# Layer 0 of a two-layer GNN kernel: per-round destination-row windows now gathered by GpSimd, q-block loads issued from ScalarE

A Trainium2 kernel in raw Bass, reviewed for correctness before it was run.

## The reference

~~~python
import numpy as np
import jax
import jax.numpy as jnp
def _softmax(x, axis=-1):
    return jax.nn.softmax(x, axis=axis)
def _gelu(x):
    return jax.nn.gelu(x, approximate=True)
def _silu(x):
    return jax.nn.silu(x)
def _sigmoid(x):
    return jax.nn.sigmoid(x)
def _layernorm(x, axis=-1, eps=1e-05):
    m = jnp.mean(x, axis=axis, keepdims=True)
    v = jnp.var(x, axis=axis, keepdims=True)
    return (x - m) / jnp.sqrt(v + eps)
def _scatter_add(tgt, idx, src, axis=0):
    return tgt.at[idx].add(src)
def _segment_sum(src, seg, n):
    return jax.ops.segment_sum(src, seg, n)
kernel_name = 'mk_gnn_resnorm_d2_gnn_r8_0cd9f9'
def setup_inputs(seed: int=0):
    np.random.seed(seed)
    _w = jnp.asarray
    def _rec_inputs():
        import jax
        import jax.numpy as jnp
        _gk = jax.random.key(seed)
        x = -0.0003713 + 1 * jax.random.normal(jax.random.fold_in(_gk, 1), (12500, 128), jnp.float32)
        src = jax.random.randint(jax.random.fold_in(_gk, 2), (400000,), 0, 12500, jnp.int32)
        dst = jax.random.randint(jax.random.fold_in(_gk, 3), (400000,), 0, 12500, jnp.int32)
        _o = jnp.argsort(dst, stable=True)
        src = src[_o]
        dst = dst[_o]
        edge_attr_64 = 0.000135552 + 1.00015 * jax.random.normal(jax.random.fold_in(_gk, 12), (400000, 64), jnp.float32)
        edge_weight = jax.random.uniform(jax.random.fold_in(_gk, 14), (400000,), jnp.float32, 0.0, 999.998)
        node_vec = jax.random.uniform(jax.random.fold_in(_gk, 15), (12500,), jnp.float32, 0.0, 999.994)
        return (x, src, dst, edge_attr_64, edge_weight, node_vec)
    x, src, dst, edge_attr_64, edge_weight, node_vec = _rec_inputs()
    def _L0_gnn_setup():
        import jax, jax.numpy as jnp
        import numpy as np
        import math
        N = 12500
        E = 100000
        IN = 128
        OUT = 128
        MSG = 64
        TDIM = 32
        HEADS = 2
        CH = OUT // HEADS
        EDGE_DIM = MSG + TDIM
        key = jax.random.key(seed)
        ks = jax.random.split(key, 16)
        s = 1.0 / math.sqrt(IN)
        se = 1.0 / math.sqrt(EDGE_DIM)
        return {'x': jax.random.normal(ks[0], (N, IN), jnp.float32), 'last_update': jax.random.uniform(ks[1], (N,), jnp.float32, 0.0, 1000.0), 't': jax.random.uniform(ks[2], (E,), jnp.float32, 0.0, 1000.0), 'msg': jax.random.normal(ks[3], (E, MSG), jnp.float32), 'edge_index': jax.random.randint(ks[4], (2, E), 0, N, jnp.int32), 'time_w': jax.random.normal(ks[5], (TDIM,), jnp.float32), 'time_b': jax.random.normal(ks[6], (TDIM,), jnp.float32) * 0.1, 'Wq': jax.random.normal(ks[7], (IN, OUT), jnp.float32) * s, 'bq': jnp.zeros((OUT,), jnp.float32), 'Wk': jax.random.normal(ks[8], (IN, OUT), jnp.float32) * s, 'bk': jnp.zeros((OUT,), jnp.float32), 'Wv': jax.random.normal(ks[9], (IN, OUT), jnp.float32) * s, 'bv': jnp.zeros((OUT,), jnp.float32), 'We': jax.random.normal(ks[10], (EDGE_DIM, OUT), jnp.float32) * se, 'Wskip': jax.random.normal(ks[11], (IN, OUT), jnp.float32) * s, 'bskip': jnp.zeros((OUT,), jnp.float32)}
    _L0_gnn_all = _L0_gnn_setup()
    _L0_gnn_in = {k: v for k, v in _L0_gnn_all.items() if k in ('time_w', 'time_b', 'Wq', 'bq', 'Wk', 'bk', 'Wv', 'bv', 'We', 'Wskip', 'bskip')}
    del _L0_gnn_all
    def _L1_gnn_setup():
        import jax, jax.numpy as jnp
        import numpy as np
        N_NODES = 12500
        N_EDGES = 200000
        C_IN = 128
        C_OUT = 128
        key = jax.random.key(seed)
        k1, k2, k3, k4, k5, k6 = jax.random.split(key, 6)
        x = jax.random.normal(k1, (N_NODES, C_IN), dtype=jnp.float32)
        rows = jax.random.randint(k2, (N_EDGES,), 0, N_NODES, dtype=jnp.int32)
        cols = jax.random.randint(k3, (N_EDGES,), 0, N_NODES, dtype=jnp.int32)
        vals = jax.random.normal(k4, (N_EDGES,), dtype=jnp.float32)
        W = jax.random.normal(k5, (C_OUT, C_IN), dtype=jnp.float32) / np.sqrt(C_IN)
        b = jax.random.normal(k6, (C_OUT,), dtype=jnp.float32) * 0.01
        return {'x': x, 'rows': rows, 'cols': cols, 'vals': vals, 'W': W, 'b': b}
    _L1_gnn_all = _L1_gnn_setup()
    _L1_gnn_in = {k: v for k, v in _L1_gnn_all.items() if k in ('W', 'b')}
    del _L1_gnn_all
    return {'x': x, 'src': src, 'dst': dst, 'edge_attr_64': edge_attr_64, 'edge_weight': edge_weight, 'node_vec': node_vec, 'L0_gnn_time_w': _L0_gnn_in['time_w'], 'L0_gnn_time_b': _L0_gnn_in['time_b'], 'L0_gnn_Wq': _L0_gnn_in['Wq'], 'L0_gnn_bq': _L0_gnn_in['bq'], 'L0_gnn_Wk': _L0_gnn_in['Wk'], 'L0_gnn_bk': _L0_gnn_in['bk'], 'L0_gnn_Wv': _L0_gnn_in['Wv'], 'L0_gnn_bv': _L0_gnn_in['bv'], 'L0_gnn_We': _L0_gnn_in['We'], 'L0_gnn_Wskip': _L0_gnn_in['Wskip'], 'L0_gnn_bskip': _L0_gnn_in['bskip'], 'L1_gnn_W': _L1_gnn_in['W'], 'L1_gnn_b': _L1_gnn_in['b']}
def reference(x, src, dst, edge_attr_64, edge_weight, node_vec, L0_gnn_time_w, L0_gnn_time_b, L0_gnn_Wq, L0_gnn_bq, L0_gnn_Wk, L0_gnn_bk, L0_gnn_Wv, L0_gnn_bv, L0_gnn_We, L0_gnn_Wskip, L0_gnn_bskip, L1_gnn_W, L1_gnn_b):
    import jax
    import jax.numpy as jnp
    def _L0_gnn_ref(x, last_update, t, msg, edge_index, time_w, time_b, Wq, bq, Wk, bk, Wv, bv, We, Wskip, bskip):
        import jax, jax.numpy as jnp
        import numpy as np
        import math
        N = 12500
        E = 100000
        IN = 128
        OUT = 128
        MSG = 64
        TDIM = 32
        HEADS = 2
        CH = OUT // HEADS
        EDGE_DIM = MSG + TDIM
        src = edge_index[0]
        dst = edge_index[1]
        rel_t = last_update[src] - t
        rel_t_enc = jnp.cos(rel_t[:, None] * time_w[None, :] + time_b)
        edge_attr = jnp.concatenate([rel_t_enc, msg], axis=-1)
        q_all = x @ Wq + bq
        k_all = x @ Wk + bk
        v_all = x @ Wv + bv
        q = q_all[dst].reshape(-1, HEADS, CH)
        k = k_all[src].reshape(-1, HEADS, CH)
        v = v_all[src].reshape(-1, HEADS, CH)
        e = (edge_attr @ We).reshape(-1, HEADS, CH)
        k = k + e
        alpha = jnp.sum(q * k, axis=-1) / math.sqrt(CH)
        m = jax.ops.segment_max(alpha, dst, num_segments=N)
        m = jnp.where(jnp.isfinite(m), m, 0.0)
        ex = jnp.exp(alpha - m[dst])
        denom = jax.ops.segment_sum(ex, dst, num_segments=N)
        a = ex / (denom[dst] + 1e-16)
        out_e = (v + e) * a[:, :, None]
        out = jax.ops.segment_sum(out_e.reshape(-1, HEADS * CH), dst, num_segments=N)
        out = out + x @ Wskip + bskip
        return out
    def _L1_gnn_ref(x, rows, cols, vals, W, b):
        import jax, jax.numpy as jnp
        import numpy as np
        N_NODES = 12500
        N_EDGES = 200000
        C_IN = 128
        C_OUT = 128
        gathered = vals[:, None] * x[cols]
        agg = jax.ops.segment_sum(gathered, rows, num_segments=N_NODES)
        return jnp.einsum('nc,oc->no', agg, W) + b
    edge_index = jnp.stack([src, dst])
    x = _layernorm(x + _L0_gnn_ref(x, node_vec, edge_weight, edge_attr_64, edge_index, L0_gnn_time_w, L0_gnn_time_b, L0_gnn_Wq, L0_gnn_bq, L0_gnn_Wk, L0_gnn_bk, L0_gnn_Wv, L0_gnn_bv, L0_gnn_We, L0_gnn_Wskip, L0_gnn_bskip), axis=-1)
    x = _layernorm(x + _L1_gnn_ref(x, src, dst, edge_weight, L1_gnn_W, L1_gnn_b), axis=-1)
    return x
_drawn_inputs = setup_inputs
def setup_inputs(seed=0):
    import zlib
    import numpy as np
    out = dict(_drawn_inputs(seed))
    spreads = {'L0_gnn_bq': (0.0, 0.1),
     'L0_gnn_bk': (0.0, 0.8),
     'L0_gnn_bv': (0.0, 0.1),
     'L0_gnn_bskip': (0.0, 0.1)}
    factors = {'L0_gnn_time_b': 3.594, 'L1_gnn_b': 8.0}
    for name, (base, spread) in spreads.items():
        noise = np.random.default_rng([zlib.crc32(name.encode()), seed]).standard_normal(out[name].shape)
        drawn = base * np.exp(spread * noise) if base else spread * noise
        out[name] = jnp.asarray(drawn.astype(out[name].dtype))
    for name, factor in factors.items():
        out[name] = (out[name] * factor).astype(out[name].dtype)
    return out
~~~

## The kernel before

This version passed the check below.

Parts that the change does not touch are left out, as marked.

~~~python
from contextlib import ExitStack
import numpy as np
import concourse.bass as bass
from concourse import mybir
F32 = mybir.dt.float32
I32 = mybir.dt.int32
BF16 = mybir.dt.bfloat16
ALU = mybir.AluOpType
ACT = mybir.ActivationFunctionType
AX = mybir.AxisListType
P = 128
G = 4
UNROLL0, UNROLL1 = 16, 8
ROUND = 8
BATCH = 2
BIG = 1e30
MAGIC = 12582912.0
FAR = 2.0 ** 100
PI = float(np.pi)
SEGMENT = 3
PI_BELOW = float(np.nextafter(np.float32(PI), np.float32(0)))
def turns_of(begin, per, loops, tiles, blocks):
# ... lines 23 to 31 left out
def build(nc, x, src, dst, attr, weight, node_vec, time_w, time_b, Wq, bq, Wk, bk, Wv, bv, We, Wskip, bskip, W1, b1, out):
    N, C = x.shape
    E, MSG = attr.shape
    TD = time_w.shape[0]
    HEADS, CH = 2, C // 2
    KV = 2 * C + 1
    NB = -(-N // P)
    NPAD = NB * P
    TAIL = N - (NB - 1) * P
    TILES = E // P
    ST = -(-TILES // G)
    STEPS = -(-(ST + NB - 1) // UNROLL0) * UNROLL0
    STEPS1 = -(-(TILES + NB - 1) // (G * UNROLL1)) * UNROLL1
    GROUPS = STEPS - NB + 1
    ROWS = ROUND * 2
    PAIRS = STEPS1 * G
    BEGIN = 26
    PER = SEGMENT * UNROLL1
    TURNS = turns_of(BEGIN, PER, STEPS1 // UNROLL1, TILES, NB)
    NT_R = len(TURNS)
    SEGS = TURNS[-1][2] + TURNS[-1][3]
    ENDS = BEGIN + -(-SEGS // PER)
    CHUNK = G * UNROLL1
    NCHUNKS = STEPS1 // UNROLL1 + 2
    RING1, MT, BR = 4, 6, 3
    TAKEN = 16 * (STEPS // ROUND)
    LOADED = 32 * (STEPS // 8)
    BINS = 112
    COLS = -(-max(GROUPS * G, PAIRS - NB + 1, -(-TILES // 8) * 8) // 8) * 8
    NT = TILES // P
    TREST = TILES - NT * P
    HB = CH + 1
    FB = 7
# ... lines 65 to 67 left out
    with ctx:
        def sb(name, shape, dt=F32):
            return ctx.enter_context(nc.sbuf_tensor(name, shape, dt))
        def sem(name):
            return ctx.enter_context(nc.semaphore(name))
        def sems(name, n):
            return [sem(f"{name}{i}") for i in range(n)]
        q_d = nc.dram_tensor("q_scratch", (NPAD, C), F32).ap()
        kv_d = nc.dram_tensor("kv_scratch", (NPAD, KV), F32).ap()
        xs_d = nc.dram_tensor("xskip_scratch", (NPAD, C), F32).ap()
        TRASH = (TILES + 1) * P
        msg_d = nc.dram_tensor("message_scratch", (TRASH + RING1 * G * P, C + 1), F32).ap()
        msg_pairs = msg_d.rearrange("(r a) c -> r a c", a=2)
        blk_d = nc.dram_tensor("block_scratch", ((PAIRS + CHUNK) * P,), BF16).ap()
        tables_d = nc.dram_tensor("tables_scratch", (P, CHUNK * NCHUNKS, 4), F32).ap()
        walk_d = nc.dram_tensor("walk_scratch", (STEPS, 4), I32).ap()
        nodes_d = nc.dram_tensor("nodes_scratch", (1 + GROUPS * G * P,), F32).ap()
        icol_i = sb("icol_i", [P, 1], I32)
        irow = sb("irow", [P, P])
        icol = sb("icol", [P, 1])
        ident = sb("ident", [P, P])
        ones = sb("ones", [P, P])
        zero = sb("zero", [P, 1])
        eps = sb("eps", [P, 1])
        We1 = sb("We1", [TD + MSG, C])
        wrow = sb("wrow", [P, TD])
# ... lines 94 to 105 left out
        VS = 2 * ROUND
        QS = 4
# ... lines 108 to 124 left out
        WALK = 4
# ... lines 126 to 132 left out
        KS = 8
# ... lines 134 to 145 left out
        featT = featT_all[0:TD + MSG, :, :]
        rel = sb("rel", [P, 2, BATCH * G])
        kve_all = sb("kve", [P, KS * G * C + 4])
        kve_flat = kve_all[:, :]
        kR = kve_all[:, 0:2 * G * C].rearrange("p (s g c) -> p s g c", s=2, g=G)
        node_row_of = kve_all[:, 2 * G * C:2 * G * C + QS * G * P].rearrange("p (s e) -> p s e", s=QS)
        drow = kve_all[0:ROWS, 6 * G * C:6 * G * C + 2 * (G * P + 1)].rearrange("p (k e) -> p k e", k=2)
        pen = oh_all[0:ROWS, QS * G * P:QS * G * P + G * P + 1]
        gap, pm, ms = (oh_all[0:ROWS, (QS + j) * G * P + 1:(QS + j + 1) * G * P + 1] for j in (1, 2, 3))
        rel0 = sb("rel0", [P, 2, ROUND, G])
        alpha = sb("alpha", [P, 2, G, ROUND, HEADS])
        shifted = sb("shifted", [P, G * ROWS])
        weights = sb("weights", [P, 2, G, ROUND, HEADS])
        walk_all = kve_flat[0:1, 0:STEPS * WALK].bitcast(I32).rearrange("p (s a) -> p s a", a=WALK)
        small = sb("small", [P, 4, ROWS])
        run = sb("run", [P, 2 * ROUND + 1, HEADS])
        run_col = sb("run_col", [ROWS, 1])
        run_junk = sb("run_junk", [ROWS, ROWS])
        drop = sb("drop", [P, ROWS])
# ... lines 165 to 173 left out
        RING_T = 8 * CHUNK
# ... lines 175 to 209 left out
        RAW = (NT + 1) * P
# ... lines 211 to 213 left out
        NODE = 4 * C + 1
        node_row = kv_flat[:, 8 * C:8 * C + 2 * FB * NODE].rearrange("p (k j c) -> p k j c", k=2, j=FB)
        node_x = feat_flat[:, 0:2 * FB * C].rearrange("p (k j c) -> p k j c", k=2, j=FB)
        THIST = -(-TILES // 8) * 8
# ... lines 218 to 223 left out
        RB = NT_R * BINS
# ... lines 225 to 243 left out
        banks = [ctx.enter_context(nc.psum_tensor(f"bank{i}", [P, 512], F32)) for i in range(8)]
# ... lines 245 to 259 left out
        s_tdump, s_ndump, s_took, s_gather = sem("s_tdump"), sem("s_ndump"), sems("s_took", ROUND), sems("s_gather", KS)
        s_msg, s_q, s_bc, s_drow = sems("s_msg", KS), sems("s_q", QS), sems("s_bc", QS), sem("s_drow")
        s_oh, s_oht, s_rel0, s_pen, s_gap = sem("s_oh"), sem("s_oht"), sem("s_rel0"), sem("s_pen"), sem("s_gap")
        s_rel, s_arg, s_ang, s_enc, s_feat, s_featc = sem("s_rel"), sem("s_arg"), sem("s_ang"), sem("s_enc"), sem("s_feat"), sem("s_featc")
        s_e, s_qg, s_prod, s_alpha, s_kve = sem("s_e"), sem("s_qg"), sem("s_prod"), sem("s_alpha"), sem("s_kve")
        s_alt, s_fwd, s_bwd, s_small, s_smallc = sem("s_alt"), sem("s_fwd"), sem("s_bwd"), sem("s_small"), sem("s_smallc")
        s_run, s_col, s_new, s_newt, s_shift = sem("s_run"), sem("s_col"), sem("s_new"), sem("s_newt"), sem("s_shift")
        s_drop, s_dropx, s_first, s_keep = sem("s_drop"), sem("s_dropx"), sem("s_first"), sem("s_keep")
        s_ex, s_wv, s_agg, s_acc = sem("s_ex"), sem("s_wv"), sem("s_agg"), sem("s_acc")
        s_wdump, s_steps = sem("s_wdump"), sem("s_steps")
        s_far = sem("s_far")
        s_hist, s_hoh, s_hmm = sem("s_hist"), sem("s_hoh"), sem("s_hmm")
        H_CHUNKS = -(-THIST // P)
        s_fin = sems("s_fin", 2)
        s_f = sems("s_f", 2)
        s_fsq = sem("s_fsq")
        s_fdone = sem("s_fdone")
        s_zero = sem("s_zero")
        s_take1, s_woh, s_srow, s_idx1 = sem("s_take1"), sem("s_woh"), sem("s_srow"), sem("s_idx1")
# ... lines 279 to 288 left out
        N_LOADS = 15
        F_PARTS = 7
        HALF = (range(0, 4), range(4, FB))
        PIECE = 8
        NDUMPS = 2 + -(-NT // PIECE) + 1
        ANG = 3
        FG = NB // FB
# ... lines 296 to 298 left out
        class Step:
# ... lines 300 to 302 left out
            def before(self, n):
                return self.s - n + 1
            def batch(self):
                return self.unroll // BATCH * self.i + self.k // BATCH
            def round(self):
                return self.unroll // ROUND * self.i + self.k // ROUND
            def use(self, slots):
# ... lines 310 to 315 left out
        def encodings(st):
            k = st.k % KS
            return feat[:, k:k + BATCH, :, 0:TD].rearrange("p s g c -> p (s g) c")
        def at(i, k, *stages, steps=STEPS, unroll=UNROLL0):
            for stage_of, ahead in stages:
                if exists(Step(i, k + ahead, unroll), steps):
# ... lines 322 to 389 left out
        WALK_BANKS = [banks[b] for b in (0, 1, 3, 4, 5, 6, 7)]
# ... lines 391 to 416 left out
        def _(sp):
# ... lines 418 to 426 left out
            for j, (w, b) in enumerate(((Wq, bq), (Wskip, bskip), (Wk, bk), (Wv, bv))):
                sp.dma_start(W[:, j * C:(j + 1) * C], w).then_inc(s_load, 16)
                sp.dma_start(bias[:, j * C:(j + 1) * C], b.rearrange("(a c) -> a c", a=1).to_broadcast([P, C])).then_inc(s_load, 16)
            sp.dma_start(We1[:, :], We).then_inc(s_load, 16)
            for row, v in ((wrow, time_w), (brow, time_b)):
                sp.dma_start(row[:, :], v.rearrange("(a d) -> a d", a=1).to_broadcast([P, TD])).then_inc(s_load, 16)
            sp.dma_start(W1n[:, :], W1).then_inc(s_load, 16)
            sp.dma_start(b1b[:, :], b1.rearrange("(a c) -> a c", a=1).to_broadcast([P, C])).then_inc(s_load, 16)
            def node_load(g, k):
                sp.dma_start(node_x[:, k, :, :], rows_of(x, g)).then_inc(s_xin[k], 16)
            def node_store(g, k):
                sp.wait_ge(s_xsk, g + 1)
                for d, lo, hi in ((q_d, 0, C), (xs_d, C, 2 * C), (kv_d, 2 * C, NODE)):
                    sp.dma_start(rows_of(d, g), node_row[:, k, :, lo:hi]).then_inc(s_nout[k], 16)
            node_load(0, 0)
            node_load(1, 1)
# ... lines 443 to 447 left out
            sp.wait_ge(s_far, 1)
            sp.dma_start(nodes_d[0:1].rearrange("(a n) -> a n", a=1), none_yet[:, :]).then_inc(s_ndump, 16)
            sp.dma_start(nodes_d[1 + E:1 + GROUPS * G * P].rearrange("(a n) -> a n", n=P), pads[0:GROUPS * G - TILES, :]).then_inc(s_ndump, 16)
            far = raw[:, 1, :].rearrange("p (j e) -> p j e", e=P)
            for lo in range(0, NT, PIECE):
                hi = min(lo + PIECE, NT)
                sp.dma_start(nodes_d[1 + lo * P * P:1 + hi * P * P].rearrange("(j t e) -> t j e", t=P, e=P), far[:, lo:hi, :]).then_inc(s_ndump, 16)
            sp.dma_start(nodes_d[1 + NT * P * P:1 + E].rearrange("(t e) -> t e", e=P), far[0:TREST, NT, :]).then_inc(s_ndump, 16)
            sp.wait_ge(s_hist, 3)
            for lo in range(0, NT, PIECE):
# ... lines 458 to 461 left out
            with sp.Fori(0, FG // 2 - 2) as i:
                for k in range(2):
                    sp.wait_ge(s_xsk, 2 * i + k + 1)
                    node_load(2 * i + k + 2, k)
                    node_store(2 * i + k, k)
            sp.wait_ge(s_xsk, FG - 3)
            node_load(FG - 2, 0)
            node_store(FG - 4, 0)
            sp.wait_ge(s_xsk, FG - 2)
            full = (FG - 1) * FB * P
            sp.dma_start(node_x[:, 1, 0:FB - 1, :], x[full:N - TAIL, :].rearrange("(j p) c -> p j c", p=P)).then_inc(s_xlast, 16)
            sp.dma_start(node_x[0:TAIL, 1, FB - 1, :], x[N - TAIL:N, :]).then_inc(s_xlast, 16)
            for g in range(FG - 3, FG):
                node_store(g, g % 2)
            for k in range(2):
                sp.wait_ge(s_nout[k], 48 * (FG // 2))
            sp.wait_ge(s_tab, 1)
            sp.wait_ge(s_proj, NB)
            sp.dma_start(walk_d.rearrange("(o s) a -> o s a", o=1), walk_all).then_inc(s_wdump, 16)
            sp.wait_ge(s_tdump, 16)
            sp.wait_ge(s_ndump, 16 * NDUMPS)
            sp.wait_ge(s_wdump, 16)
            sp.dma_start(walk_i[:, :, :], walk_d[0:ROUND, :].rearrange("(o s) a -> o s a", o=1)).then_inc(s_steps, 16)
            sp.wait_ge(s_zero, 16 * (4 + -(-NT // PIECE)))
            sp.wait_ge(s_steps, 16)
            sp.wait_ge(s_tab, 2)
            def SpStep(i, k):
                return Step(i, k, ROUND)
            def parity(i):
                return i & 1 if isinstance(i, int) else within(sp.compute_val(i & 1), 1)
            def took_load(st, grp, half, landed=0, formed=0):
                wait(sp, s_took[st.k], landed)
                if st.k == 0:
                    wait(sp, s_rel0, formed)
                slot = half * ROUND + st.k
                if not isinstance(half, int):
                    slot = within(slot, VS - 1)
                sp.dma_start(took[:, bass.ds(slot, 1), :, :].rearrange("p s g a -> p (s g) a"),
                             tables_d[:, bass.ds(grp * G, G), :]).then_inc(s_took[st.k], 16)
            def step_load(st, half, other, landed, formed, freed, rows, walked):
                k, r, n = st.k, st.k % QS, 2 * st.k
                follows = exists(SpStep(st.i + 1, 0), STEPS)
                later, row, rest, blk = several(mybir.EngineType.SP, walk_i[0:1, k, :], E)
                later, grp = within(later, GROUPS - 1), within(blk * -1 + st.s, GROUPS - 1)
                row, rest, blk = within(row, E - P), within(rest, E - G * P), within(blk, NB - 1)
                if k == ROUND - 1 and follows:
                    sp.dma_start(walk_i[:, :, :], walk_d[bass.ds(ROUND * (st.i + 1), ROUND), :].rearrange("(o s) a -> o s a", o=1)).then_inc(s_steps, 16)
                if follows:
                    took_load(SpStep(st.i + 1, k), later, other, landed, formed)
                from_prev = nodes_d[bass.ds(grp * G * P, G * P + 1)].rearrange("(a n) -> a n", a=1).to_broadcast([2, G * P + 1])
                wait(sp, s_feat, st.before(KS))
                sp.dma_start(feat[:, k, 0, TD:TD + MSG], attr[bass.ds(row, P), :]).then_inc(s_msg[k], 16)
                sp.dma_start(feat[:, k, 1:G, TD:TD + MSG],
                             attr[P:E, :][bass.ds(rest, (G - 1) * P), :].rearrange("(g p) c -> p g c", p=P)).then_inc(s_msg[k], 16)
                wait(sp, s_oht, st.before(QS))
                sp.dma_start(node_row_of[:, r, :], nodes_d[1:1 + GROUPS * G * P][bass.ds(grp * (G * P), G * P)].rearrange("(a n) -> a n", a=1)
                             .to_broadcast([P, G * P])).then_inc(s_bc[r], 16)
                wait(sp, s_qg, st.before(QS))
                sp.dma_start(qb[:, r, :], q_d[bass.ds(blk * P, P), :]).then_inc(s_q[r], 16)
                if k == 0:
                    wait(sp, s_pen, freed)
                    wait(sp, s_gap, freed)
                    wait(sp, s_drow, rows)
                if k % BATCH == BATCH - 1:
                    wait(sp, s_arg, SpStep(st.i, k + 1 + ROUND).batch() - VS // BATCH + 1)
                if k == ROUND - 1 and follows:
                    sp.wait_ge(s_steps, walked)
                sp.dma_start(drow[n:n + 2, bass.ds(half, 1), :].rearrange("p k e -> p (k e)"), from_prev).then_inc(s_drow, 16)
            def step_loads(i):
                half, other = parity(i), parity(i + 1)
                landed, formed, freed, rows, walked = (v if isinstance(i, int) else sp.compute_val(v) for v in (16 * (i + 1), i, i - 1, 16 * ROUND * i, 16 * (i + 2)))
                for k in range(ROUND):
                    step_load(SpStep(i, k), half, other, landed, formed, freed, rows, walked)
            for k in range(ROUND):
                blk = several(mybir.EngineType.SP, blk_i[0:1, k:k + 1], NB - 1)[0]
                took_load(SpStep(0, k), within(blk * -1 + k, GROUPS - 1), 0)
            rounds(sp, step_loads, STEPS // ROUND)
            sp.wait_ge(s_wv, STEPS)
            sp.wait_ge(s_acc, STEPS)
            def close0_load(g, k):
                sp.dma_start(as_blocks(f_in[k]), rows_of(xs_d, g)).then_inc(s_fin[k], 16)
            close0_load(0, 0)
# ... lines 544 to 548 left out
            def chunk_load(m):
# ... lines 550 to 552 left out
                if not isinstance(m, int) or m > 1:
                    sp.wait_ge(s_posw, UNROLL1 * (m - 1) + 1)
                sp.dma_start(ring_t[:, bass.ds(at, CHUNK), :], tables_d[:, bass.ds(m * CHUNK, CHUNK), :]).then_inc(s_chunk, 16)
            def row_load(st):
                wait(sp, s_inblk, st.before(KS))
                sp.dma_start(blk_row[0:NB, st.k, :], blk_d[bass.ds(st.s * (G * P), G * P)].rearrange("(a n) -> a n", a=1)
                             .to_broadcast([NB, G * P])).then_inc(s_msg[st.k], 16)
            def seg_loads(i, k):
                q = PER * (i - BEGIN) + SEGMENT * k
                rows = several(mybir.EngineType.SP, seg_row_i[0:1, bass.ds(q, SEGMENT)], TRASH // 2 - P)
                for b in range(SEGMENT):
                    sg = Segment(Step1(i, k), b)
                    wait(sp, s_sagg, sg.before(MT))
                    sp.dma_start(mt[:, sg.slot(MT), :, :], msg_pairs[bass.ds(within(rows[b], TRASH // 2 - P), P), :, :]).then_inc(s_took[sg.slot(MT)], 16)
            def loads1(i, pairs, segs):
                if segs and pairs:
# ... lines 569 to 581 left out
            ROWS_AHEAD = 12
            sp.wait_ge(s_tdump, 16)
            chunk_load(0)
            for k in range(2):
                sp.wait_ge(s_f[k], F_PARTS * (FG // 2 - 1) + 4)
            for n in range(KS):
                row_load(Step1(0, n))
# ... lines 589 to 606 left out
            def close1_store(g, k):
                sp.wait_ge(s_fdone, FG + g + 1)
                sp.dma_start(rows_of(out, g), as_blocks(f_out[k])).then_inc(s_gout[k], 16)
            with sp.Fori(0, FG // 2 - 1) as i:
                for k in range(2):
                    close1_store(2 * i + k, k)
            close1_store(FG - 2, 0)
            sp.wait_ge(s_fdone, 2 * FG)
            sp.dma_start(out[full:full + (FB - 1) * P, :].rearrange("(j p) c -> p j c", p=P),
                         as_blocks(f_out[1])[:, 0:FB - 1, :]).then_inc(s_gout[1], 16)
            sp.dma_start(out[N - TAIL:N, :], as_blocks(f_out[1])[0:TAIL, FB - 1, :]).then_inc(s_gout[1], 16)
            sp.wait_ge(s_gout[0], 16 * (FG // 2))
            sp.wait_ge(s_gout[1], 16 * (FG // 2) + 16)
        @block.gpsimd
        def _(pool):
            pool.iota(icol_i[:, :], pattern=[[0, 1]], base=0, channel_multiplier=1).then_inc(s_iota, 1)
            pool.iota(istep_i[:, :], pattern=[[1, STEPS]], base=0, channel_multiplier=0).then_inc(s_iota, 1)
            for k in range(2):
                pool.wait_ge(s_nout[k], 48 * (FG // 2))
            def gather_stage(st):
                k, j = st.k % KS, st.k
                pool.wait_ge(s_took[j % ROUND], 16 * st.use(ROUND))
                wait(pool, s_kve, st.before(KS))
                pool.nop(nofuse=True)
                for g in range(G):
                    pool.indirect_dma_start(kv[:, k, g, :], None, kv_d,
                                            bass.IndirectOffsetOnAxis(ap=took[:, j, g, 0:1].bitcast(I32), axis=0)).then_inc(s_gather[k], 16)
            def arg_stage(st):
                k = st.k % KS
                for j in range(BATCH):
                    pool.wait_ge(s_gather[k + j], 16 * G * (UNROLL0 // KS * st.i + st.k // KS + 1))
                r = st.k // BATCH % 2
                wait(pool, s_arg, st.batch() - 1)
                pool.tensor_tensor(rel[:, r, :].rearrange("p (s g) -> p s g", g=G), kv[:, k:k + BATCH, :, 2 * C],
                                   took[:, st.k:st.k + BATCH, :, 2], ALU.subtract).then_inc(s_rel, 1)
                pool.wait_ge(s_rel, st.batch() + 1)
                wait(pool, s_feat, st.s + BATCH - KS)
                pool.tensor_tensor(encodings(st), rel[:, r, :].unsqueeze(2).to_broadcast([P, BATCH * G, TD]),
                                   wrow[:, :].unsqueeze(1).to_broadcast([P, BATCH * G, TD]), ALU.mult).then_inc(s_arg, 1)
            def gathers(i):
                for k in range(UNROLL0):
                    at(i, k, (gather_stage, 0))
                    if k % BATCH == 0:
                        at(i, k, (arg_stage, -BATCH))
            rounds(pool, gathers)
            arg_stage(Step(LOOPS - 1, UNROLL0 - BATCH))
            pool.wait_ge(s_acc, STEPS)
            pool.iota(ipair_i, pattern=[[P, PAIRS]], base=0, channel_multiplier=0).then_inc(s_pair, 1)
            pool.wait_ge(s_pair, 1)
            pool.tensor_copy(ipair, ipair_i).then_inc(s_pair, 1)
            pool.wait_ge(s_pair, 2)
            pool.memset(acc1[:, :], 0.0).then_inc(s_acc1, 1)
# ... lines 659 to 677 left out
        def _(pe):
# ... lines 679 to 686 left out
            pe.wait_ge(s_load, 16 * N_LOADS)
            pe.transpose(banks[2][:, 0:NB], last_upd[0:NB, :], ident[0:NB, 0:NB]).then_inc(s_lut, 1)
            pe.wait_ge(s_tw, NT + 1)
            for bank, (lo, hi) in zip(WALK_BANKS, chunks(TILES - 1)):
                pe.matmul(bank[:, 0:hi - lo], ident[:, P - 1:P].to_broadcast([P, P]), dst_t[:, lo:hi], start=True, stop=True).then_inc(s_last, 1)
            pe.wait_ge(s_walk, 1)
            for j in range(2):
                w = STEPS // 2
                pe.matmul(banks[3 + j][:, 0:w], ones[0:NB - 1, :], late_row[0:NB - 1, j * w:(j + 1) * w], start=True, stop=True).then_inc(s_last, 1)
            pe.wait_ge(s_load, 16 * N_LOADS)
            pe.transpose(banks[5][:, 0:C], W1n[:, :], ident[:, :]).then_inc(s_w1t, 1)
            pe.wait_ge(s_const2, 1)
            def turned(i, n):
# ... lines 700 to 827 left out
            SEG_BANKS = (4, 5, 7)
# ... lines 829 to 843 left out
            pe.wait_ge(s_tab1, 1)
            pe.wait_ge(s_fdone, FG)
            second(pe, body1)
            pe.wait_ge(s_sadd, PER * (ENDS - BEGIN))
# ... lines 848 to 858 left out
        def _(act):
# ... lines 860 to 873 left out
            def turned(i):
                for n in range(2 * FB):
                    b = 2 * FB * i + n
                    act.wait_ge(s_xt, b + 1)
                    wait(act, s_proj, b - 1)
                    act.activation(xT[:, n % 2, :], banks[n % 2][:, 0:P], ACT.Copy).then_inc(s_xtc, 1)
            node_rounds(act, turned)
            def weigh_stage(st):
                n = st.round()
                act.wait_ge(s_ex, n + 1)
# ... lines 884 to 889 left out
                op.then_inc(s_wv, 1)
            def featc_stage(st):
                act.wait_ge(s_feat, st.s + 1)
                wait(act, s_e, st.before(2))
                act.activation(featT[:, st.k % 2, :], featT_ps, ACT.Copy).then_inc(s_featc, 1)
            def sine_stage(st):
                act.wait_ge(s_ang, ANG * (st.batch() + 1))
                enc = encodings(st)
                act.activation(enc, enc, ACT.Sin, bias=zero[:, :], scale=-2.0 * PI_BELOW).then_inc(s_enc, 1)
            def gap_stage(st):
                n, par = st.round(), st.k // ROUND
                act.wait_ge(s_drow, 16 * ROUND * (n + 1))
                wait(act, s_new, n)
                wait(act, s_small, n)
                act.activation(gap, drow[:, par, 1:G * P + 1], ACT.Identity, scale=-1.0, bias=drow[:, par, 0:1]).then_inc(s_gap, 1)
            def smallc_stage(st):
                n = st.round()
                act.wait_ge(s_small, n + 1)
                wait(act, s_first, n)
                act.activation(small[:, :, :].rearrange("p a r -> p (a r)"), small_ps, ACT.Copy).then_inc(s_smallc, 1)
            def exp_stage(st):
# ... lines 911 to 916 left out
                act.wait_ge(s_drop, n + 1)
                wait(act, s_keep, 3 * n)
                act.activation(drop[:, :], drop[:, :], ACT.Exp, bias=zero[:, :]).then_inc(s_dropx, 1)
            def body(i):
                for k in range(UNROLL0):
                    sines = [(sine_stage, 16)] if k % BATCH == 0 else []
                    gaps = [(gap_stage, 7)] if first_of(k, 7, ROUND) else []
                    smalls = [(smallc_stage, 5)] if first_of(k, 5, ROUND) else []
                    exps = [(exp_stage, 3), (dropx_stage, 3)] if first_of(k, 3, ROUND) else []
                    at(i, k, (featc_stage, 15), (weigh_stage, 2), *sines, *gaps, *exps, *smalls)
            act.wait_ge(s_const2, 1)
            act.wait_ge(s_load, 16 * N_LOADS)
            pipeline(act, body)
            def root0(i, k):
                act.wait_ge(s_f[k], F_PARTS * (i + 1) - 1)
                act.activation(std[:, k, :], mv[:, k, :, 1], ACT.Sqrt, bias=eps[:, :]).then_inc(s_fsq, 1)
            def close0(i):
                for k in range(2):
                    root0(i, k)
# ... lines 936 to 988 left out
        def _(dve):
# ... lines 990 to 1006 left out
            dve.tensor_copy(icol[:, :], icol_i[:, :])
            dve.tensor_copy(istep[:, :], istep_i[:, :]).then_inc(s_const, 1)
            dve.wait_ge(s_const, 3)
            dve.tensor_scalar(trash[:, :], irow[:, 0:RING1 * G], float(P), icol[:, 0:1], ALU.mult, ALU.add)
            dve.tensor_scalar(ident_b[:, :], irow[:, :], icol[:, 0:1], None, ALU.is_equal)
            dve.tensor_scalar(ident[:, :], irow[:, :], icol[:, 0:1], None, ALU.is_equal).then_inc(s_ident, 1)
            dve.wait_ge(s_ident, 1)
            dve.tensor_scalar(minus_id[:, :], ident[0:ROWS, 0:ROWS], -1.0, None, ALU.mult)
# ... lines 1015 to 1044 left out
            dve.wait_ge(s_cmp, 2)
            dve.tensor_reduce(before[:, :], late_tiles[:, G - 1:G * (ST - 1):G], AX.X, ALU.add).then_inc(s_cmp, 1)
            dve.wait_ge(s_cmp, 3)
            dve.tensor_tensor(at_step[:, :], before[:, :], icol[:, :], ALU.add).then_inc(s_cmp, 1)
            dve.wait_ge(s_cmp, 4)
            dve.tensor_scalar(late_row[:, 0:STEPS], istep[:, :], at_step[:, 0:1], None, ALU.is_gt).then_inc(s_walk, 1)
            dve.wait_ge(s_last, len(chunks(TILES - 1)) + 2)
            w = STEPS // 2
            for j in range(2):
                op = dve.tensor_copy(base_was[:, j * w:(j + 1) * w], banks[3 + j][:, 0:w])
            op.then_inc(s_cmp, 1)
            dve.wait_ge(s_cmp, 5)
            dve.tensor_copy(blk_i[:, :], base_was[0:1, :])
            dve.tensor_copy(walk_all[:, :, 3], base_was[0:1, :])
            dve.tensor_tensor(istep[:, :], istep[:, :], base_was[:, :], ALU.subtract).then_inc(s_cmp, 1)
            dve.wait_ge(s_cmp, 6)
            dve.tensor_copy(walk_all[:, 0:STEPS - ROUND, 0], istep[0:1, ROUND:STEPS])
            dve.memset(walk_all[:, STEPS - ROUND:STEPS, 0], 0)
            dve.tensor_scalar(walk_all[:, :, 1], istep[0:1, :], float(G * P), float(E - P), ALU.mult, ALU.min)
            dve.tensor_scalar(walk_all[:, :, 2], istep[0:1, :], float(G * P), float(E - G * P), ALU.mult, ALU.min)
            dve.tensor_scalar(base_was[:, :], base_was[:, :], float(P), None, ALU.mult).then_inc(s_tab, 1)
            dve.wait_ge(s_load, 16 * N_LOADS)
            dve.tensor_scalar(W[:, 0:C], W[:, 0:C], CH ** -0.5, None, ALU.mult)
            dve.tensor_scalar(bias[:, 0:C], bias[:, 0:C], CH ** -0.5, None, ALU.mult)
            dve.tensor_scalar(wrow[:, :], wrow[:, :], 0.5 / PI, None, ALU.mult)
            dve.tensor_scalar(brow[:, :], brow[:, :], 0.5 / PI, 0.25, ALU.mult, ALU.add).then_inc(s_const2, 1)
            dve.wait_ge(s_const2, 1)
            dve.wait_ge(s_luc, 1)
            def nodes(i):
                for k in range(2):
                    g = 2 * i + k
                    if not isinstance(i, int) or i:
                        dve.wait_ge(s_nout[k], 48 * i)
                        dve.nop(nofuse=True)
                    dve.tensor_copy(node_row[:, k, :, 4 * C], lu_t[:, bass.ds(g * FB, FB)])
                    for j in range(FB):
                        dve.wait_ge(s_proj, g * FB + j + 1)
                        dve.tensor_tensor(node_row[:, k, j, 0:4 * C], banks[6 + (k * FB + j) % 2][:, :], bias, ALU.add).then_inc(s_node, 1)
                    dve.wait_ge(s_node, (g + 1) * FB)
                    xs = node_row[:, k, :, C:2 * C]
                    dve.tensor_tensor(xs, xs, node_x[:, k, :, :], ALU.add).then_inc(s_xsk, 1)
            node_rounds(dve, nodes)
            dve.tensor_reduce(before1[:, :], late_tiles, AX.X, ALU.add).then_inc(s_cmp, 1)
            dve.wait_ge(s_cmp, 7)
            dve.tensor_scalar(at_pair[:, :], before1[:, :], icol[:, 0:1], float(P), ALU.add, ALU.mult)
            def halves(out, step, at):
                dve.wait_ge(s_hist, at)
                dve.tensor_scalar(out, out, MAGIC, None, ALU.add).then_inc(s_hist, 1)
                dve.wait_ge(s_hist, at + 1)
                dve.tensor_scalar(out, out, MAGIC, None, ALU.subtract).then_inc(s_hist, 1)
            dve.wait_ge(s_zero, 16 * (4 + -(-NT // PIECE)))
# ... lines 1096 to 1104 left out
            for j in range(H_CHUNKS):
# ... lines 1106 to 1109 left out
                dve.tensor_tensor(h_oh[j % 2][1][:, 0:n, :], h_hi[:, j * P:j * P + n].unsqueeze(2).to_broadcast([P, n, 7]),
                                  irow[:, 0:7].unsqueeze(1).to_broadcast([P, n, 7]), ALU.is_equal).then_inc(s_hoh, 1)
            by_bin = ident[:, :].rearrange("p (t l) -> p t l", l=16)
            dve.wait_ge(s_hmm, H_CHUNKS)
# ... lines 1114 to 1161 left out
            def angle(n):
                def stage_of(st):
# ... lines 1164 to 1167 left out
                    else:
                        dve.wait_ge(s_arg, st.batch() + 1)
                    if n == 0:
                        op = dve.tensor_tensor(a, a, brow[:, :].unsqueeze(1).to_broadcast([P, BATCH * G, TD]), ALU.add)
# ... lines 1172 to 1178 left out
            def ve_stage(st):
                wait(dve, s_wv, st.before(VS))
                dve.wait_ge(s_e, st.s + 1)
                dve.tensor_tensor(vR[:, st.k, :, :, 0:CH], kv[:, st.k % KS, :, C:2 * C].rearrange("p g (h c) -> p g h c", h=HEADS),
# ... lines 1183 to 1187 left out
            def onehotT_stage(st):
                r = st.k % QS
                dve.wait_ge(s_bc[r], 16 * st.use(QS))
                wait(dve, s_qg, st.before(QS))
                dve.tensor_scalar(ohT[:, r, :], node_row_of[:, r, :], node_of[:, bass.ds(st.s, 1)], None, ALU.is_equal).then_inc(s_oht, 1)
            def product_stage(st):
                dve.wait_ge(s_qg, st.s + 1)
                dve.wait_ge(s_kve, st.s + 1)
                wait(dve, s_alpha, st.before(2))
                dve.tensor_tensor(prod[:, st.k % 2, :], kR[:, st.k % 2, :, :].rearrange("p g c -> p (g c)"), q_ps[st.k % 2][:, :], ALU.mult).then_inc(s_prod, 1)
            def alpha_stage(st):
                par = st.k // ROUND
                dve.wait_ge(s_prod, st.s + 1)
                wait(dve, s_shift, st.round() - 1)
                dve.tensor_reduce(alpha[:, par, :, st.k % ROUND, :], prod[:, st.k % 2, :].rearrange("p (g h c) -> p g h c", g=G, h=HEADS),
                                  AX.X, ALU.add).then_inc(s_alpha, 1)
            def rel0_stage(st):
                par = st.k // ROUND
                for j in range(ROUND):
                    dve.wait_ge(s_took[j], 16 * st.use(ROUND))
                wait(dve, s_oh, ROUND * (st.round() - 1))
                dve.tensor_tensor(rel0[:, par, :, :], took[:, st.k:st.k + ROUND, :, 1],
                                  base_of[:, bass.ds(st.s, ROUND)].unsqueeze(2).to_broadcast([P, ROUND, G]), ALU.subtract).then_inc(s_rel0, 1)
            def onehot_stage(st):
                dve.wait_ge(s_rel0, st.round() + 1)
                wait(dve, s_agg, st.before(QS))
                dve.tensor_tensor(oh[:, st.k % QS, :, :], irow[:, :].unsqueeze(1).to_broadcast([P, G, P]),
                                  rel0[:, st.k // ROUND, st.k % ROUND, :].unsqueeze(2).to_broadcast([P, G, P]), ALU.is_equal).then_inc(s_oh, 1)
            def pen_stage(st):
                n, par = st.round(), st.k // ROUND
                dve.wait_ge(s_drow, 16 * ROUND * (n + 1))
                wait(dve, s_bwd, n)
                wait(dve, s_small, n)
                dve.tensor_tensor(pen[:, 0:G * P], drow[:, par, 0:G * P], drow[:, par, 1:G * P + 1], ALU.subtract).then_inc(s_pen, 1)
            def forward_stage(st):
                n = st.round()
                dve.wait_ge(s_alt, n + 1)
                dve.wait_ge(s_pen, n + 1)
                wait(dve, s_small, n)
                dve.tensor_tensor_scan(pm, pen[:, 0:G * P], alphaT_ps, -BIG, ALU.add, ALU.max).then_inc(s_fwd, 1)
            def backward_stage(st):
# ... lines 1229 to 1249 left out
            def first_stage(st):
# ... lines 1251 to 1253 left out
                dve.tensor_tensor(is_first[:, :].rearrange("p (s h) -> p s h", h=HEADS), of_heads(3),
                                  node_of[:, bass.ds(st.s, ROUND)].unsqueeze(2).to_broadcast([P, ROUND, HEADS]), ALU.is_equal).then_inc(s_first, 1)
            def col_stage(st):
                n = st.round()
# ... lines 1258 to 1266 left out
            def new_stage(st):
                n = st.round()
                dve.wait_ge(s_col, n + 1)
                dve.wait_ge(s_gap, n + 1)
                dve.wait_ge(s_small, n + 1)
                dve.scalar_tensor_tensor(out=ms, in0=gap, scalar=run_col[:, 0:1], in1=ms, op0=ALU.add, op1=ALU.max).then_inc(s_new, 1)
            def shift_stage(st):
# ... lines 1274 to 1499 left out
_INS = ['x', 'src', 'dst', 'edge_attr_64', 'edge_weight', 'node_vec', 'L0_gnn_time_w', 'L0_gnn_time_b', 'L0_gnn_Wq', 'L0_gnn_bq',
        'L0_gnn_Wk', 'L0_gnn_bk', 'L0_gnn_Wv', 'L0_gnn_bv', 'L0_gnn_We', 'L0_gnn_Wskip', 'L0_gnn_bskip', 'L1_gnn_W', 'L1_gnn_b']
def kernel(**inputs):
# ... lines 1503 to 1508 left out
    for name in _INS:
        a = _np.ascontiguousarray(inputs[name])
        arrays[f"in_{name}_dram"] = a
        args.append(nc.dram_tensor(f"in_{name}_dram", a.shape, _mybir.dt.from_np(a.dtype), kind="ExternalInput").ap())
    out = nc.dram_tensor("out_dram", inputs["x"].shape, _mybir.dt.float32, kind="ExternalOutput").ap()
# ... lines 1514 to 1517 left out
~~~

## The change

The change takes work off the SP queue in the attention loop. SP used to issue one broadcast load of `drow` per step, eight per round. The kernel now builds a DRAM table of overlapping 513-element windows, and GpSimd fetches all 16 rows of a round with one indirect DMA driven by precomputed group indices. The q-block loads move to the ScalarE queue, so SP keeps the table, feature and node-row loads.

~~~diff
--- before.py
+++ after.py
@@ -80,8 +80,9 @@
         msg_pairs = msg_d.rearrange("(r a) c -> r a c", a=2)
         blk_d = nc.dram_tensor("block_scratch", ((PAIRS + CHUNK) * P,), BF16).ap()
         tables_d = nc.dram_tensor("tables_scratch", (P, CHUNK * NCHUNKS, 4), F32).ap()
         walk_d = nc.dram_tensor("walk_scratch", (STEPS, 4), I32).ap()
+        windows_d = nc.dram_tensor("windows_scratch", (GROUPS, G * P + 1), F32).ap()
         nodes_d = nc.dram_tensor("nodes_scratch", (1 + GROUPS * G * P,), F32).ap()
         icol_i = sb("icol_i", [P, 1], I32)
         irow = sb("irow", [P, P])
         icol = sb("icol", [P, 1])
@@ -151,8 +152,10 @@
         node_row_of = kve_all[:, 2 * G * C:2 * G * C + QS * G * P].rearrange("p (s e) -> p s e", s=QS)
         drow = kve_all[0:ROWS, 6 * G * C:6 * G * C + 2 * (G * P + 1)].rearrange("p (k e) -> p k e", k=2)
         pen = oh_all[0:ROWS, QS * G * P:QS * G * P + G * P + 1]
         gap, pm, ms = (oh_all[0:ROWS, (QS + j) * G * P + 1:(QS + j + 1) * G * P + 1] for j in (1, 2, 3))
+        drow_i, drow_sel = sb("drow_i", [ROWS, STEPS // ROUND], I32), sb("drow_sel", [ROWS, ROUND])
+        drow_at = sb("drow_at", [ROWS, 2], I32)
         rel0 = sb("rel0", [P, 2, ROUND, G])
         alpha = sb("alpha", [P, 2, G, ROUND, HEADS])
         shifted = sb("shifted", [P, G * ROWS])
         weights = sb("weights", [P, 2, G, ROUND, HEADS])
@@ -265,9 +268,9 @@
         s_alt, s_fwd, s_bwd, s_small, s_smallc = sem("s_alt"), sem("s_fwd"), sem("s_bwd"), sem("s_small"), sem("s_smallc")
         s_run, s_col, s_new, s_newt, s_shift = sem("s_run"), sem("s_col"), sem("s_new"), sem("s_newt"), sem("s_shift")
         s_drop, s_dropx, s_first, s_keep = sem("s_drop"), sem("s_dropx"), sem("s_first"), sem("s_keep")
         s_ex, s_wv, s_agg, s_acc = sem("s_ex"), sem("s_wv"), sem("s_agg"), sem("s_acc")
-        s_wdump, s_steps = sem("s_wdump"), sem("s_steps")
+        s_wdump, s_steps, s_windows, s_drowi, s_drowat = sem("s_wdump"), sem("s_steps"), sem("s_windows"), sem("s_drowi"), sem("s_drowat")
         s_far = sem("s_far")
         s_hist, s_hoh, s_hmm = sem("s_hist"), sem("s_hoh"), sem("s_hmm")
         H_CHUNKS = -(-THIST // P)
         s_fin = sems("s_fin", 2)
@@ -479,8 +482,11 @@
             sp.wait_ge(s_proj, NB)
             sp.dma_start(walk_d.rearrange("(o s) a -> o s a", o=1), walk_all).then_inc(s_wdump, 16)
             sp.wait_ge(s_tdump, 16)
             sp.wait_ge(s_ndump, 16 * NDUMPS)
+            sp.dma_start(windows_d[:, 0:G * P - 1], nodes_d[0:GROUPS * G * P].rearrange("(g n) -> g n", n=G * P)[:, 0:G * P - 1]).then_inc(s_windows, 16)
+            sp.dma_start(windows_d[:, G * P - 1:G * P + 1],
+                         nodes_d[1:1 + GROUPS * G * P].rearrange("(g n) -> g n", n=G * P)[:, G * P - 2:G * P]).then_inc(s_windows, 16)
             sp.wait_ge(s_wdump, 16)
             sp.dma_start(walk_i[:, :, :], walk_d[0:ROUND, :].rearrange("(o s) a -> o s a", o=1)).then_inc(s_steps, 16)
             sp.wait_ge(s_zero, 16 * (4 + -(-NT // PIECE)))
             sp.wait_ge(s_steps, 16)
@@ -497,42 +503,34 @@
                 if not isinstance(half, int):
                     slot = within(slot, VS - 1)
                 sp.dma_start(took[:, bass.ds(slot, 1), :, :].rearrange("p s g a -> p (s g) a"),
                              tables_d[:, bass.ds(grp * G, G), :]).then_inc(s_took[st.k], 16)
-            def step_load(st, half, other, landed, formed, freed, rows, walked):
-                k, r, n = st.k, st.k % QS, 2 * st.k
+            def step_load(st, half, other, landed, formed, walked):
+                k, r = st.k, st.k % QS
                 follows = exists(SpStep(st.i + 1, 0), STEPS)
                 later, row, rest, blk = several(mybir.EngineType.SP, walk_i[0:1, k, :], E)
                 later, grp = within(later, GROUPS - 1), within(blk * -1 + st.s, GROUPS - 1)
-                row, rest, blk = within(row, E - P), within(rest, E - G * P), within(blk, NB - 1)
+                row, rest = within(row, E - P), within(rest, E - G * P)
                 if k == ROUND - 1 and follows:
                     sp.dma_start(walk_i[:, :, :], walk_d[bass.ds(ROUND * (st.i + 1), ROUND), :].rearrange("(o s) a -> o s a", o=1)).then_inc(s_steps, 16)
                 if follows:
                     took_load(SpStep(st.i + 1, k), later, other, landed, formed)
-                from_prev = nodes_d[bass.ds(grp * G * P, G * P + 1)].rearrange("(a n) -> a n", a=1).to_broadcast([2, G * P + 1])
                 wait(sp, s_feat, st.before(KS))
                 sp.dma_start(feat[:, k, 0, TD:TD + MSG], attr[bass.ds(row, P), :]).then_inc(s_msg[k], 16)
+                if k % BATCH == 0:
+                    wait(sp, s_arg, SpStep(st.i, k + BATCH + ROUND).batch() - VS // BATCH + 1)
+                if k == ROUND - 1 and follows:
+                    sp.wait_ge(s_steps, walked)
                 sp.dma_start(feat[:, k, 1:G, TD:TD + MSG],
                              attr[P:E, :][bass.ds(rest, (G - 1) * P), :].rearrange("(g p) c -> p g c", p=P)).then_inc(s_msg[k], 16)
                 wait(sp, s_oht, st.before(QS))
                 sp.dma_start(node_row_of[:, r, :], nodes_d[1:1 + GROUPS * G * P][bass.ds(grp * (G * P), G * P)].rearrange("(a n) -> a n", a=1)
                              .to_broadcast([P, G * P])).then_inc(s_bc[r], 16)
-                wait(sp, s_qg, st.before(QS))
-                sp.dma_start(qb[:, r, :], q_d[bass.ds(blk * P, P), :]).then_inc(s_q[r], 16)
-                if k == 0:
-                    wait(sp, s_pen, freed)
-                    wait(sp, s_gap, freed)
-                    wait(sp, s_drow, rows)
-                if k % BATCH == BATCH - 1:
-                    wait(sp, s_arg, SpStep(st.i, k + 1 + ROUND).batch() - VS // BATCH + 1)
-                if k == ROUND - 1 and follows:
-                    sp.wait_ge(s_steps, walked)
-                sp.dma_start(drow[n:n + 2, bass.ds(half, 1), :].rearrange("p k e -> p (k e)"), from_prev).then_inc(s_drow, 16)
             def step_loads(i):
                 half, other = parity(i), parity(i + 1)
-                landed, formed, freed, rows, walked = (v if isinstance(i, int) else sp.compute_val(v) for v in (16 * (i + 1), i, i - 1, 16 * ROUND * i, 16 * (i + 2)))
+                landed, formed, walked = (v if isinstance(i, int) else sp.compute_val(v) for v in (16 * (i + 1), i, 16 * (i + 2)))
                 for k in range(ROUND):
-                    step_load(SpStep(i, k), half, other, landed, formed, freed, rows, walked)
+                    step_load(SpStep(i, k), half, other, landed, formed, walked)
             for k in range(ROUND):
                 blk = several(mybir.EngineType.SP, blk_i[0:1, k:k + 1], NB - 1)[0]
                 took_load(SpStep(0, k), within(blk * -1 + k, GROUPS - 1), 0)
             rounds(sp, step_loads, STEPS // ROUND)
@@ -622,8 +620,21 @@
             pool.iota(icol_i[:, :], pattern=[[0, 1]], base=0, channel_multiplier=1).then_inc(s_iota, 1)
             pool.iota(istep_i[:, :], pattern=[[1, STEPS]], base=0, channel_multiplier=0).then_inc(s_iota, 1)
             for k in range(2):
                 pool.wait_ge(s_nout[k], 48 * (FG // 2))
+            pool.wait_ge(s_drowi, 4)
+            pool.wait_ge(s_windows, 32)
+            def rows_stage(st):
+                n, par = st.round(), st.k // ROUND
+                wait(pool, s_drow, 16 * (n - 1))
+                pool.tensor_copy(drow_at[:, par:par + 1], drow_i[:, bass.ds(n, 1)]).then_inc(s_drowat, 1)
+                pool.wait_ge(s_drowat, n + 1)
+                wait(pool, s_pen, n - 1)
+                wait(pool, s_gap, n - 1)
+                wait(pool, s_small, n - 1)
+                pool.nop(nofuse=True)
+                pool.indirect_dma_start(drow[:, par, :], None, windows_d,
+                                        bass.IndirectOffsetOnAxis(ap=drow_at[:, par:par + 1], axis=0)).then_inc(s_drow, 16)
             def gather_stage(st):
                 k, j = st.k % KS, st.k
                 pool.wait_ge(s_took[j % ROUND], 16 * st.use(ROUND))
                 wait(pool, s_kve, st.before(KS))
@@ -645,8 +656,10 @@
                                    wrow[:, :].unsqueeze(1).to_broadcast([P, BATCH * G, TD]), ALU.mult).then_inc(s_arg, 1)
             def gathers(i):
                 for k in range(UNROLL0):
                     at(i, k, (gather_stage, 0))
+                    if k % ROUND == ROUND // 2:
+                        rows_stage(Step(i, k))
                     if k % BATCH == 0:
                         at(i, k, (arg_stage, -BATCH))
             rounds(pool, gathers)
             arg_stage(Step(LOOPS - 1, UNROLL0 - BATCH))
@@ -895,11 +908,16 @@
             def sine_stage(st):
                 act.wait_ge(s_ang, ANG * (st.batch() + 1))
                 enc = encodings(st)
                 act.activation(enc, enc, ACT.Sin, bias=zero[:, :], scale=-2.0 * PI_BELOW).then_inc(s_enc, 1)
+            def q_load(st):
+                r = st.k % QS
+                blk = several(mybir.EngineType.Activation, blk_i[0:1, bass.ds(st.s, 1)], NB - 1)[0]
+                wait(act, s_qg, st.before(QS))
+                act.dma_start(qb[:, r, :], q_d[bass.ds(blk * P, P), :]).then_inc(s_q[r], 16)
             def gap_stage(st):
                 n, par = st.round(), st.k // ROUND
-                act.wait_ge(s_drow, 16 * ROUND * (n + 1))
+                act.wait_ge(s_drow, 16 * (n + 1))
                 wait(act, s_new, n)
                 wait(act, s_small, n)
                 act.activation(gap, drow[:, par, 1:G * P + 1], ACT.Identity, scale=-1.0, bias=drow[:, par, 0:1]).then_inc(s_gap, 1)
             def smallc_stage(st):
@@ -922,9 +940,13 @@
                     sines = [(sine_stage, 16)] if k % BATCH == 0 else []
                     gaps = [(gap_stage, 7)] if first_of(k, 7, ROUND) else []
                     smalls = [(smallc_stage, 5)] if first_of(k, 5, ROUND) else []
                     exps = [(exp_stage, 3), (dropx_stage, 3)] if first_of(k, 3, ROUND) else []
-                    at(i, k, (featc_stage, 15), (weigh_stage, 2), *sines, *gaps, *exps, *smalls)
+                    at(i, k, (featc_stage, 15), (q_load, 16), (weigh_stage, 2), *sines, *gaps, *exps, *smalls)
+            act.wait_ge(s_tab, 2)
+            act.wait_ge(s_proj, NB)
+            for j in range(2):
+                act.wait_ge(s_nout[j], 48 * (FG // 2))
             act.wait_ge(s_const2, 1)
             act.wait_ge(s_load, 16 * N_LOADS)
             pipeline(act, body)
             def root0(i, k):
@@ -1057,8 +1079,17 @@
             dve.tensor_copy(blk_i[:, :], base_was[0:1, :])
             dve.tensor_copy(walk_all[:, :, 3], base_was[0:1, :])
             dve.tensor_tensor(istep[:, :], istep[:, :], base_was[:, :], ALU.subtract).then_inc(s_cmp, 1)
             dve.wait_ge(s_cmp, 6)
+            dve.tensor_tensor(drow_sel[:, :], ident[0:ROWS, 0:ROWS:2], ident[0:ROWS, 1:ROWS:2], ALU.add).then_inc(s_drowi, 1)
+            by_round = late_row[0:ROWS, 0:STEPS].rearrange("p (n r) -> p n r", r=ROUND)
+            dve.wait_ge(s_drowi, 1)
+            dve.tensor_tensor(by_round, istep[0:ROWS, :].rearrange("p (n r) -> p n r", r=ROUND),
+                              drow_sel[:, :].unsqueeze(1).to_broadcast([ROWS, STEPS // ROUND, ROUND]), ALU.mult).then_inc(s_drowi, 1)
+            dve.wait_ge(s_drowi, 2)
+            dve.tensor_reduce(late_row[0:ROWS, STEPS:STEPS + STEPS // ROUND], by_round, AX.X, ALU.add).then_inc(s_drowi, 1)
+            dve.wait_ge(s_drowi, 3)
+            dve.tensor_copy(drow_i[:, :], late_row[0:ROWS, STEPS:STEPS + STEPS // ROUND]).then_inc(s_drowi, 1)
             dve.tensor_copy(walk_all[:, 0:STEPS - ROUND, 0], istep[0:1, ROUND:STEPS])
             dve.memset(walk_all[:, STEPS - ROUND:STEPS, 0], 0)
             dve.tensor_scalar(walk_all[:, :, 1], istep[0:1, :], float(G * P), float(E - P), ALU.mult, ALU.min)
             dve.tensor_scalar(walk_all[:, :, 2], istep[0:1, :], float(G * P), float(E - G * P), ALU.mult, ALU.min)
@@ -1214,9 +1245,9 @@
                 dve.tensor_tensor(oh[:, st.k % QS, :, :], irow[:, :].unsqueeze(1).to_broadcast([P, G, P]),
                                   rel0[:, st.k // ROUND, st.k % ROUND, :].unsqueeze(2).to_broadcast([P, G, P]), ALU.is_equal).then_inc(s_oh, 1)
             def pen_stage(st):
                 n, par = st.round(), st.k // ROUND
-                dve.wait_ge(s_drow, 16 * ROUND * (n + 1))
+                dve.wait_ge(s_drow, 16 * (n + 1))
                 wait(dve, s_bwd, n)
                 wait(dve, s_small, n)
                 dve.tensor_tensor(pen[:, 0:G * P], drow[:, par, 0:G * P], drow[:, par, 1:G * P + 1], ALU.subtract).then_inc(s_pen, 1)
             def forward_stage(st):
~~~

## The check

The check is the build for the chip, then a run in the instruction-level simulator with its race detector on. The run must end, and the outputs must be finite and agree with the reference within bounds. The ways it can end:

A. it passes
B. a data race: two accesses to the same memory (SBUF, PSUM or DRAM) that nothing orders, a PSUM bank conflict among them
C. a semaphore race: a wait that different increments can meet, or an increment or clear that is not ordered with a wait and can change what the wait sees
D. deadlock or hang: instructions wait on each other for ever, whether the build finds the cycle, the simulator stops, or the run times out
E. NaN or inf turns up in an output or on the way
F. wrong values: finite, but they differ from the reference by more than the check allows
G. a read of memory that was never written or still holds another tile's data, or an access out of bounds
H. the build refuses the kernel: no space, an operand or instruction that the hardware rules do not allow, or a check of the builder such as low-precision accumulation
I. the chip stops the program with an error

## The review, before the run

Numbers used: NB = 98, STEPS = 880, GROUPS = 783, ROWS = 16, 110 rounds, FG = 14.

**Window contents: safe.** The first copy fills columns 0..510 with `nodes[512g + c]`. The second fills 511..512 from `nodes_d[1:...]` columns 510..511, which are `nodes[512g+511]` and `nodes[512g+512]`. The last element read is index 400896 of 400897. Both copies follow the wait for `16 * NDUMPS`, and GpSimd waits for 32.

**Indices: safe.** `drow_sel[r, k]` is 1 only where r is 2k or 2k+1. The masked sum therefore gives step minus block for step 8n + r//2, exact in fp32 and at most 782. The PE reads of `late_row` finished under the `s_last` wait. The scratch needs `late_row` to be at least 990 wide; its definition is not shown, but the existing `0:STEPS` slices suggest it is wider. `s_drowi` ends at 4, as waited.

**`drow` against `walk_all`: safe.** `drow` starts at column 3072 of `kve_all`, and `walk_all` covers 0..3519 of partition 0. `rows_stage` for round 0 comes after gathers 0..4. Their `s_took` waits follow SP's `sp.wait_ge(s_wdump, 16)`.

**Reuse of a `drow` half: safe.** Round n waits for `s_pen`, `s_gap` and `s_small` at n-1, so every user of round n-2 is done.

**SP reordering: safe.** The `s_arg` wait with `k + BATCH + ROUND` at even k protects the same pair of `took` slots one step earlier. `s_feat` and `s_oht` still guard their own buffers.

**q loads: mostly safe.** `wait(act, s_qg, st.before(QS))` guards the slot and keeps one DMA at a time on each `s_q[r]`. ACT waits for `s_tab` 2 and all of `s_nout`. A hidden alias of `qb` with a dumped region would need an order, and ACT itself does not wait for `s_ndump`.

**Deadlock: none found.** Rows n need the k/v sums only up to step 8n-4. Those come before `pen` and `gap` of round n in the pipeline, as far as the visible stage offsets show.

**Least trusted: the count on `s_drow`.** The old code issued a round's rows only after `wait(sp, s_drow, rows)` with `rows = 16 * ROUND * i`, so every earlier round had landed. The new code waits for `16 * (n - 1)`, which covers only rounds up to n-2. That suits the two slots of `drow_at`, but round n-1 may still be in flight when round n is issued on the same semaphore.

Take round 5. `rows_stage(5)` needs `s_drow` >= 64, then issues its DMA. DMAs 4 and 5 can both be pending. `pen_stage` and `gap_stage` of round 4 wait for 80, which is rounds 0..3 plus 16 more. Those 16 can come from DMA 5, or from a mix of both. The wait in `rows_stage(6)`, also 80, is equally ambiguous.

The Trainium skill (DMA: Bandwidth & Descriptors) says exactly this about two in-flight DMAs sharing a semaphore, and asks for one semaphore per in-flight slot.

Nothing else appears to close the gap:
- `s_pen` >= n-1 only proves that `pen` of round n-2 ran.
- The `s_kve` wait at gather 8n+4 covers step 8n-4. With feature copies 15 steps ahead, that sum sits roughly 13 to 15 steps ahead on the VectorE.
- `gap` is 7 steps ahead on ACT, and `pen` is probably close to that. Round n-1's consumers then fall after step 8n-4's sum.

The rest of the kernel avoids this pattern. `s_gather`, `s_msg`, `s_q` and `s_bc` are split per slot, `s_took` per step of a round, and `took_load` also waits for the same semaphore's previous load with `wait(sp, s_took[st.k], landed)`. In practice the older gather has probably landed, so values would be right, but a detector working from ordering should object.

Chances: A 27%, B 9%, C 53%, D 4%, E 1%, F 2%, G 1%, H 3%, I 0%.

Forecast: C

## The result

The version passed the check. It also gave the right result on a Trainium2 chip.

## Which parts matter

Each of these was run through the same check:

- the change without its part at lines 926 to 1218 (from `at(i, k, (featc_stage, 15), (weigh_stage, 2), *sines, *gaps, *exps, *s`) of the kernel before: deadlocked ("DeadlockException: Deadlock detected! / simulate(): machine quiescent with 39 timeline(s) still parked — deadlock: /   core 0 I-10271: parked on SemWait { wait: SyncWait { sync_type: semaphore, id: 169, ant_name: Some("s_ang"), wait_mode: sem_ge_imm, wait_value: Some(3), wait_reg: None }, receive_overhead_ns: 8 }")

## Why

**The round windows on one semaphore, `s_drow`.** This was the doubtful place. On `s_drow`, `rows_stage(n)` has only `wait(pool, s_drow, 16 * (n - 1))`, so that line alone lets gather n-1 be in flight when gather n is issued.

An order that closes this lies between the two calls, in GpSimd program order. `rows_stage(n-1)` runs at step 8n-4. The k/v gathers of steps 8n and 8n+1 are issued after it, on the same GpSimd DMA path.

At step 8n+2, `at(i, k, (arg_stage, -BATCH))` runs `arg_stage` for steps 8n and 8n+1. It waits on `pool.wait_ge(s_gather[k + j], 16 * G * (UNROLL0 // KS * st.i + st.k // KS + 1))`. For step 8n that is slot 0 at 64·(n+1). The next gathers on that slot belong to step 8n+8 and are not yet issued, so the value means the full count. `rows_stage(n)` comes only at step 8n+4.

The Trainium skill (DMA: Bandwidth & Descriptors) supplies the link. On the GpSimd path all 16 engines post the +1 whatever the shape, rings are consumed in order, and each +1 lands only after every earlier write of that engine. On that account, a full count on the later k/v gathers implies that gather n-1 and its increments have landed.

Round 5 as an example: `arg_stage` of step 40 passes before `rows_stage(5)` at step 44. By then gather 4 is in and `s_drow` is 80. The waits for `16 * (n + 1)` in `pen_stage` and `gap_stage` can be met only by the rounds they mean.

Slips that would break this are moving `rows_stage` so that no `s_gather` wait separates two rounds, or dropping those waits. Two gathers could then feed one count. Not run.

**Reuse of the two `drow` halves.** Gather n overwrites the half of round n-2. `wait(pool, s_pen, n - 1)` and `wait(pool, s_gap, n - 1)` cover its readers on VectorE and ScalarE. The `s_small` wait at n-1 and the `s_kve` wait in `gather_stage` stand beside them, so whether one less in either would race is not shown. Not run.

**The index column.** The copy into `drow_at` reuses the slot of gather n-2, which the wait of `16 * (n - 1)` covers. `pool.wait_ge(s_drowat, n + 1)` orders the copy before the DMA reads its offsets.

**Window contents.** Column c of window g must be `nodes[512g + c]`. The second copy starts from `nodes_d[1:...]` and takes columns 510 and 511, which are elements 512g+511 and 512g+512. Without the shift, the last two columns would each be one node early. Not run.

**q loads.** `wait(act, s_qg, st.before(QS))` frees the slot. The `s_nout` waits at 48·7 on ACT put the table stores first.

**The run with a part left out.** Without the part at lines 926 to 1218, a wait on `s_ang` at 3 stays parked. The message names no engine, but 3 is the count of the first `sine_stage` wait on ACT. That part holds the only increments of `s_drowi`. In code order on GpSimd, `pool.wait_ge(s_drowi, 4)` comes before every `arg_stage`. With no `s_arg`, VectorE's angle stages have nothing to start from and `s_ang` stays short.

**Not settled.** The left-out run shows only that the parts belong together. It does not test the order on `s_drow`. No message shows by which rule the race detector accepted it. The DVE and PE stage offsets are not printed, so another order may also exist.

## On a chip

This version gave the right result on a Trainium2 chip, so the question is only how far that result reaches. As far as the printed code shows, the order of successive `drow` gathers rests on how GpSimd-issued DMAs post their semaphore, as the DMA page of the Trainium skill describes it. Nothing shown varies the DMA timing.

## The review in hindsight

The forecast was wrong. The step that failed is "Nothing else appears to close the gap". The list under it covered `s_pen`, the `s_kve` wait and the readers of `drow`, but not the `s_gather` waits in `arg_stage`. Those run on GpSimd between `rows_stage(n-1)` and `rows_stage(n)`, several of them on gathers issued later than the window gather in question.

The round 5 example therefore assumed that DMAs 4 and 5 can both be pending. Counting GpSimd's own sequence from step 36 to step 44 shows the wait for the gathers of steps 40 and 41 in between.

The skill's warning about two DMAs on one semaphore was applied without first establishing that two are in flight. The same page also describes the strongly ordered increments that all 16 engines post on this path.

The review was right on the window contents, the index arithmetic, the half reuse and the absence of a deadlock.

## What to carry to other kernels

Before calling a shared DMA semaphore ambiguous, list every wait the issuing engine passes between the two issues, waits on other semaphores included. For each such wait, check whether the DMA it waits for was issued after the earlier one, and whether its count could be full while the earlier one is still open. Here the answer rested on all 16 engines posting a strongly ordered increment for a GpSimd-issued DMA. A count on an SP or ACT DMA need not give that cover, because unused engines' shares are written at once. A new kernel should wait on the earlier DMA's own semaphore, or have one semaphore per in-flight slot, and not lean on such cover. When cover does come from a neighbouring stage, moving either stage can remove it, so recount after any reordering.
